# A change to a kernel

A Trainium2 kernel in Tile for eight cores. Each change is traced through the code before it is run; then its result is given, and at the end why.

## The reference

~~~python
import numpy as np
import jax
import jax.numpy as jnp
def _softmax(x, axis=-1):
    return jax.nn.softmax(x, axis=axis)
def _gelu(x):
    return jax.nn.gelu(x, approximate=True)
def _silu(x):
    return jax.nn.silu(x)
def _sigmoid(x):
    return jax.nn.sigmoid(x)
def _layernorm(x, axis=-1, eps=1e-05):
    m = jnp.mean(x, axis=axis, keepdims=True)
    v = jnp.var(x, axis=axis, keepdims=True)
    return (x - m) / jnp.sqrt(v + eps)
def _scatter_add(tgt, idx, src, axis=0):
    return tgt.at[idx].add(src)
def _segment_sum(src, seg, n):
    return jax.ops.segment_sum(src, seg, n)
kernel_name = 'mk_seq_preln_d1_jaxref_r8_412ad1'
def setup_float32(seed: int=0):
    np.random.seed(seed)
    _w = jnp.asarray
    def _L0_attn_setup():
        import jax, jax.numpy as jnp
        import numpy as np
        HIDDEN = 256
        N_HEADS = 16
        HEAD_DIM = HIDDEN // N_HEADS
        def rotate_half(x):
            x1, x2 = jnp.split(x, 2, axis=-1)
            return jnp.concatenate([-x2, x1], axis=-1)
        key = jax.random.key(0)
        k0, k1, k2, k3, k4 = jax.random.split(key, 5)
        B, S = (1, 256)
        scale = 1.0 / np.sqrt(HIDDEN)
        return {'hidden_states': jax.random.normal(k0, (B, S, HIDDEN), dtype=jnp.float32), 'Wq': jax.random.normal(k1, (HIDDEN, HIDDEN), dtype=jnp.float32) * scale, 'Wk': jax.random.normal(k2, (HIDDEN, HIDDEN), dtype=jnp.float32) * scale, 'Wv': jax.random.normal(k3, (HIDDEN, HIDDEN), dtype=jnp.float32) * scale, 'Wo': jax.random.normal(k4, (HIDDEN, HIDDEN), dtype=jnp.float32) * scale, 'gate': jnp.zeros((1, N_HEADS, 1, 1), dtype=jnp.float32)}
    _L0_attn_in = _L0_attn_setup()
    def _L0_ffn_setup():
        import jax, jax.numpy as jnp
        import numpy as np
        B, S, H, F, E, K = (2, 128, 256, 688, 8, 2)
        key = jax.random.key(0)
        k0, k1, k2, k3, k4 = jax.random.split(key, 5)
        x = jax.random.normal(k0, (B, S, H), dtype=jnp.float32)
        router_w = jax.random.normal(k1, (E, H), dtype=jnp.float32) * 0.02
        gate_w = jax.random.normal(k2, (E, F, H), dtype=jnp.float32) * 0.02
        up_w = jax.random.normal(k3, (E, F, H), dtype=jnp.float32) * 0.02
        down_w = jax.random.normal(k4, (E, H, F), dtype=jnp.float32) * 0.02
        return {'x': x, 'router_w': router_w, 'gate_w': gate_w, 'up_w': up_w, 'down_w': down_w}
    _L0_ffn_in = _L0_ffn_setup()
    _d = {'L0_attn_hidden_states': _L0_attn_in['hidden_states'], 'L0_attn_Wq': _L0_attn_in['Wq'], 'L0_attn_Wk': _L0_attn_in['Wk'], 'L0_attn_Wv': _L0_attn_in['Wv'], 'L0_attn_Wo': _L0_attn_in['Wo'], 'L0_attn_gate': _L0_attn_in['gate'], 'L0_ffn_router_w': _L0_ffn_in['router_w'], 'L0_ffn_gate_w': _L0_ffn_in['gate_w'], 'L0_ffn_up_w': _L0_ffn_in['up_w'], 'L0_ffn_down_w': _L0_ffn_in['down_w']}
    _x0 = _d['L0_attn_hidden_states']
    _d['L0_attn_hidden_states'] = jax.random.normal(jax.random.fold_in(jax.random.key(0), 1), (1, 1024, 256), dtype=_x0.dtype)
    del _x0
    return _d
def reference_float32(L0_attn_hidden_states, L0_attn_Wq, L0_attn_Wk, L0_attn_Wv, L0_attn_Wo, L0_attn_gate, L0_ffn_router_w, L0_ffn_gate_w, L0_ffn_up_w, L0_ffn_down_w):
    def _L0_attn_ref(hidden_states, Wq, Wk, Wv, Wo, gate):
        import jax, jax.numpy as jnp
        import numpy as np
        HIDDEN = 256
        N_HEADS = 16
        HEAD_DIM = HIDDEN // N_HEADS
        def rotate_half(x):
            x1, x2 = jnp.split(x, 2, axis=-1)
            return jnp.concatenate([-x2, x1], axis=-1)
        B, S, H = hidden_states.shape
        q = hidden_states @ Wq.T
        k = hidden_states @ Wk.T
        v = hidden_states @ Wv.T
        inv_freq = 1.0 / 10000.0 ** (jnp.arange(0, H, 2, dtype=jnp.float32) / H)
        t = jnp.arange(S, dtype=jnp.float32)
        freqs = t[:, None] * inv_freq[None, :]
        emb = jnp.concatenate([freqs, freqs], axis=-1)[None]
        cos, sin = (jnp.cos(emb), jnp.sin(emb))
        q = q * cos + rotate_half(q) * sin
        k = k * cos + rotate_half(k) * sin
        def split_heads(x):
            return x.reshape(B, S, N_HEADS, HEAD_DIM).transpose(0, 2, 1, 3)
        q, k, v = (split_heads(q), split_heads(k), split_heads(v))
        k_feat = jax.nn.elu(k) + 1.0
        memory = jnp.einsum('bhsd,bhse->bhde', k_feat, v)
        norm_term = k_feat.sum(axis=2)
        q_feat = jax.nn.elu(q) + 1.0
        mem_out = jnp.einsum('bhsd,bhde->bhse', q_feat, memory)
        denom = jnp.einsum('bhsd,bhd->bhs', q_feat, norm_term)[..., None]
        mem_out = mem_out / denom
        scale = 1.0 / jnp.sqrt(jnp.float32(HEAD_DIM))
        scores = jnp.einsum('bhqd,bhkd->bhqk', q, k) * scale
        attn = jnp.einsum('bhqk,bhkd->bhqd', jax.nn.softmax(scores, axis=-1), v)
        g = jax.nn.sigmoid(gate)
        combined = g * mem_out + (1.0 - g) * attn
        combined = combined.transpose(0, 2, 1, 3).reshape(B, S, H)
        return combined @ Wo.T
    def _L0_ffn_ref(x, router_w, gate_w, up_w, down_w):
        import jax, jax.numpy as jnp
        import numpy as np
        B, S, H, F, E, K = (2, 128, 256, 688, 8, 2)
        b, s, h = x.shape
        xf = x.reshape(-1, h)
        logits = xf @ router_w.T
        top_v, top_i = jax.lax.top_k(logits, K)
        probs = jax.nn.softmax(top_v.astype(jnp.float32), axis=-1).astype(logits.dtype)
        combine = jnp.sum(jax.nn.one_hot(top_i, E, dtype=x.dtype) * probs[..., None], axis=1)
        g = jnp.einsum('th,efh->etf', xf, gate_w)
        u = jnp.einsum('th,efh->etf', xf, up_w)
        y = jnp.einsum('etf,ehf->eth', jax.nn.silu(g) * u, down_w)
        out = jnp.einsum('te,eth->th', combine, y)
        return out.reshape(b, s, h)
    x = L0_attn_hidden_states
    x = x + _L0_attn_ref(_layernorm(x, axis=-1), L0_attn_Wq, L0_attn_Wk, L0_attn_Wv, L0_attn_Wo, L0_attn_gate)
    x = x + _L0_ffn_ref(_layernorm(x, axis=-1), L0_ffn_router_w, L0_ffn_gate_w, L0_ffn_up_w, L0_ffn_down_w)
    return x
_drawn_inputs = setup_float32
def setup_float32(seed=0):
    import zlib
    import numpy as np
    out = dict(_drawn_inputs(seed))
    spreads = {'L0_attn_gate': (0.0, 0.8)}
    factors = {'L0_ffn_router_w': 3.276,
     'L0_ffn_gate_w': 2.879,
     'L0_ffn_up_w': 2.855,
     'L0_ffn_down_w': 2.86}
    for name, (base, spread) in spreads.items():
        noise = np.random.default_rng([zlib.crc32(name.encode()), seed]).standard_normal(out[name].shape)
        drawn = base * np.exp(spread * noise) if base else spread * noise
        out[name] = jnp.asarray(drawn.astype(out[name].dtype))
    for name, factor in factors.items():
        out[name] = (out[name] * factor).astype(out[name].dtype)
    return out
def setup_inputs():
    return {k: jnp.asarray(v).astype(jnp.bfloat16) for k, v in setup_float32(0).items()}
def reference(**inputs):
    out = reference_float32(**{k: v.astype(jnp.float32) for k, v in inputs.items()})
    return jax.tree.map(lambda v: v.astype(jnp.bfloat16), out)
~~~

## The kernel

This version passes the check below. Parts that the changes do not touch are left out, as marked.

~~~python
import ml_dtypes
import numpy as np
import concourse.bass as bass
import concourse.tile as tile
from concourse import mybir
F32 = mybir.dt.float32
BF = mybir.dt.bfloat16
ALU = mybir.AluOpType
AF = mybir.ActivationFunctionType
CORES = ("core_a", "core_b", "hbm")
GROUPS = [list(range(8))]
S, H, NH, HD, E, FF = 1024, 256, 16, 16, 8, 688
T = 128
NCH = 6
CH = [128] * 5 + [48]
CAP = 64
GU = 112
BOUND = 4.0 * 78.0
def input_shard_spec():
    return {
        "L0_attn_hidden_states": (None, CORES, None),
        "L0_ffn_gate_w": (CORES, None, None),
        "L0_ffn_up_w": (CORES, None, None),
        "L0_ffn_down_w": (CORES, None, None),
    }
def _rope_table():
    inv = (1.0 / np.float32(10000.0) ** (np.arange(0, H, 2, dtype=np.float32) / np.float32(H))).astype(np.float32)
    t = np.arange(S, dtype=np.float32)
    fr = (t[:, None] * inv[None, :]).astype(np.float32).astype(np.float64)
    c, s = np.cos(fr).T, np.sin(fr).T
    tab = np.stack([c, -s, s], axis=1)
    tab = tab.reshape(128, 3, 8, T).transpose(2, 0, 1, 3)
    return np.ascontiguousarray(tab).astype(ml_dtypes.bfloat16)
def _const_table():
    p = np.arange(128)
    ident = np.eye(128)
    mask8 = (p[:, None] // HD == np.arange(8)[None, :]).astype(np.float64)
    mask4 = ((p[:, None] // HD) % 4 == np.arange(4)[None, :]).astype(np.float64)
    z = np.zeros((128, 4))
    return np.concatenate([ident, mask8, mask4, z], axis=1).astype(ml_dtypes.bfloat16)
def _slot_table():
    p = np.arange(128)
    tri = (p[:, None] < p[None, :]).astype(np.float64) - 256.0 * np.eye(128)
    iota = np.broadcast_to(np.arange(CAP) - 256.0, (128, CAP))
    return np.concatenate([tri, iota], axis=1).astype(ml_dtypes.bfloat16)
def kernel(tc: tile.TileContext, ins: dict, outs: list) -> None:
    nc = tc.nc
# ... lines 48 to 52 left out
    with tc.sbuf_pool(name="sb", bufs=1) as sp, tc.sbuf_pool(name="wk", bufs=2) as wk, tc.psum_pool(name="ps", bufs=1) as pp:
        def mtile(name, shape=(128, 512), dt=F32):
            return pp.tile(list(shape), dt, tag="m", bufs=4, name=name)
        gw, uw, dw = ins["L0_ffn_gate_w"], ins["L0_ffn_up_w"], ins["L0_ffn_down_w"]
        wn = {n: sp.tile([128, 2, H], BF, name=f"wn_{n}") for n in "qkvo"}
        xt = sp.tile([128, H], BF, name="xt")
        cst = sp.tile([128, 144], BF, name="cst")
        rope = sp.tile([128, 3, T], BF, name="rope")
        gate = sp.tile([128, NH], BF, name="gate")
        gn = sp.tile([128, NCH, H], BF, name="gn")
        un = sp.tile([128, NCH, H], BF, name="un")
        dn = sp.tile([128, 2, FF], BF, name="dn")
        rw_n = sp.tile([8, H], BF, name="rw_n")
        slot = sp.tile([128, 128 + CAP], BF, name="slot")
        def wload(eng, n):
            eng.dma_start(out=wn[n][:], in_=ins[f"L0_attn_W{n}"].rearrange("(a p) h -> p a h", p=128))
        nc.scalar.dma_start(out=cst[:], in_=cst_d[:])
        nc.sync.dma_start(out=xt[:], in_=x_d[0])
        wload(nc.sync, "k")
        wload(nc.scalar, "q")
        wload(nc.scalar, "v")
        nc.scalar.dma_start(out=gate[:], in_=ins["L0_attn_gate"].rearrange("a h b c -> a (h b c)").to_broadcast([128, NH]))
        pid = nc.sync.partition_id()
        nc.sync.dma_start(out=rope[:], in_=rope_d[bass.ds(pid, 1)].rearrange("a p c t -> (a p) c t"))
# ... lines 77 to 82 left out
        def late_loads():
            nc.vector.memset(wn["o"][:, 0, 0:1], 0.0)
            for t_, d_ in ((gn, gw), (un, uw)):
                nc.sync.dma_start(out=t_[0:48, 5], in_=d_[0, 640:688])
            wload(nc.sync, "o")
            nc.sync.dma_start(out=rw_n[:], in_=ins["L0_ffn_router_w"][:, :])
            nc.sync.dma_start(out=slot[:], in_=slot_d[:])
        ident = cst[:, 0:128]
        mask8 = cst[:, 128:136]
        zz = sp.tile([128, 512], BF, name="zz")
        nc.vector.memset(zz[:], 0.0)
        mask = sp.tile([128, 4, T], BF, name="mask")
        tab = sp.tile([128, 4], F32, name="tab")
# ... lines 96 to 98 left out
        va = sp.tile([128, NH, 17], BF, name="va")
        nc.vector.memset(va[:, :, 16:17], 1.0)
        kt_all = [sp.tile([128, 8, T], BF, name=f"kt_all{j}") for j in range(2)]
        va_all = sp.tile([128, 8, NH * 17], BF, name="va_all")
        mb_all = sp.tile([128, 8, 38], BF, name="mb_all")
        pw = [4 * CH[c] + H for c in range(NCH - 1)] + [2 * GU + H]
        w_all = [sp.tile([128, 8, pw[c]], BF, name=f"w_all{c}") for c in range(NCH)]
        o_all = sp.tile([128, 8, H], BF, name="o_all")
        shared = [t[:] for t in kt_all + [va_all, mb_all] + w_all + [o_all]]
        def stats(src, tag, between=None):
            st = wk.tile([128, 6], F32, name=f"st{tag}")
            mv = wk.tile([128, 2], F32, name=f"mv{tag}")
            ve = wk.tile([128, 1], F32, name=f"ve{tag}")
            r = sp.tile([128, 1], F32, name=f"r{tag}")
            nc.vector.bn_stats(out=st[:], in_=src)
            nc.vector.bn_aggr(out=mv[:], in_=st[:])
            nc.vector.tensor_scalar(out=ve[:], in0=mv[:, 1:2], scalar1=1e-5, scalar2=None, op0=ALU.add)
            nc.gpsimd.tensor_tensor(out=r[:], in0=ve[:], in1=tab[:, 2:3], op=ALU.pow)
            return mv, r
        with tc.collective(replica_groups=GROUPS, shared_outs=shared, sems=11) as cc:
            sem_i = [0]
            def gather(dst, src):
                s = cc.sems[sem_i[0]]
                sem_i[0] += 1
                inc = cc.remote_dma_broadcast_einops(dst[:], src, remote_sem=s, repeat="R p f -> S p R f")
                cc.wait_inc(s, inc, acquire=[dst[:]])
            order = tc.manual_schedule(engines={mybir.EngineType.PE, mybir.EngineType.Activation, mybir.EngineType.DVE, mybir.EngineType.Pool})
            order.__enter__()
            xn = sp.tile([128, H], BF, name="xn")
            wbox = [mtile("wps")[:, 0:512]]
            def warm(n, cols=512):
                for _ in range(n):
                    nc.tensor.matmul(wbox[0][:, 0:cols], lhsT=zz[:, 0:128], rhs=zz[:, 0:cols], start=True, stop=True)
            mv1, r1 = stats(xt[:], "a")
            nc.vector.tensor_copy(mask[:], cst[:, 136:140].unsqueeze(2).to_broadcast([128, 4, T]))
            nc.vector.tensor_scalar(out=xn[:], in0=xt[:], scalar1=mv1[:, 0:1], scalar2=r1[:], op0=ALU.subtract, op1=ALU.mult)
            warm(6)
            wT = {}
            def wtrans(n, eng):
                ps = mtile(f"wt_{n}", (128, 1024), BF)
                for a in range(2):
                    for k in range(2):
                        nc.tensor.transpose(ps[:, k * 256 + a * 128 : k * 256 + a * 128 + 128], wn[n][:, a, k * 128 : (k + 1) * 128], ident)
                t = sp.tile([128, 2, H], BF, name=f"wT_{n}")
                nc.scalar.copy(t[:].rearrange("p k o -> p (k o)"), ps[:, 0:512])
                wT[n] = t
            wtrans("k", nc.scalar)
            wtrans("q", nc.scalar)
            gc = sp.tile([128, NH], F32, name="gc")
            ge = sp.tile([128, NH], F32, name="ge")
            nc.vector.tensor_scalar(out=gc[:], in0=gate[:], scalar1=-80.0, scalar2=None, op0=ALU.max)
            nc.scalar.activation(out=ge[:], in_=gc[:], func=AF.Exp, scale=-1.0)
            xp = mtile("xp", (128, 1024), BF)
            for k in range(2):
                nc.tensor.transpose(xp[:, k * 128 : (k + 1) * 128], xn[:, k * 128 : (k + 1) * 128], ident)
            xT = sp.tile([128, 2, T], BF, name="xT")
            nc.vector.tensor_copy(xT[:].rearrange("p k t -> p (k t)"), xp[:, 0:256])
            wtrans("v", nc.scalar)
            def proj(n):
                ps = mtile(f"pr_{n}")
                for j in range(2):
                    for k in range(2):
                        nc.tensor.matmul(ps[:, j * 128 : (j + 1) * 128], lhsT=wT[n][:, k, j * 128 : (j + 1) * 128], rhs=xT[:, k, :], start=(k == 0), stop=(k == 1))
                return ps[:, 0:256].rearrange("p (j t) -> p j t", j=2)
            rot = {n: sp.tile([128, 2, T], BF, name=f"rot{n}") for n in "kq"}
            def rotary(ps, n, j):
                t1 = wk.tile([128, T], BF, name=f"rt1{n}")
                t2 = wk.tile([128, T], BF, name=f"rt2{n}")
                nc.vector.tensor_tensor(out=t1[:], in0=ps[:, j], in1=rope[:, 0], op=ALU.mult)
                nc.vector.tensor_tensor(out=t2[:], in0=ps[:, 1 - j], in1=rope[:, 1 + j], op=ALU.mult)
                nc.vector.tensor_tensor(out=rot[n][:, j], in0=t1[:], in1=t2[:], op=ALU.add)
            qd = [sp.tile([128, 4, T], BF, name=f"qd{j}") for j in range(2)]
            def qmask(j):
                nc.vector.tensor_tensor(out=qd[j][:], in0=rot["q"][:, j : j + 1].to_broadcast([128, 4, T]), in1=mask[:], op=ALU.mult)
            kT, qT = rot["k"], rot["q"]
            def elu_pre(src, n):
                m = wk.tile([128, 2, T], BF, name=f"em{n}")
                f = wk.tile([128, 2, T], BF, name=f"ef{n}")
                nc.vector.tensor_scalar(out=m[:], in0=src[:], scalar1=0.0, scalar2=None, op0=ALU.min)
                nc.vector.tensor_scalar(out=f[:], in0=src[:], scalar1=0.0, scalar2=None, op0=ALU.max)
                return m, f
            def elu_exp(m, n):
                ex = wk.tile([128, 2, T], BF, name=f"ee{n}")
                nc.scalar.activation(out=ex[:], in_=m[:], func=AF.Exp)
                return ex
            def elu_add(f, ex, n):
                o = sp.tile([128, 2, T], BF, name=f"elu{n}")
                nc.vector.tensor_tensor(out=o[:], in0=f[:], in1=ex[:], op=ALU.add)
                return o
# ... lines 188 to 197 left out
            qsb = sp.tile([128, 2, T], BF, name="qsb")
            nc.scalar.copy(qsb[:].rearrange("p j t -> p (j t)"), qps.rearrange("p j t -> p (j t)"))
            ksb = sp.tile([128, 2, T], BF, name="ksb")
            nc.scalar.copy(ksb[:].rearrange("p j t -> p (j t)"), kps.rearrange("p j t -> p (j t)"))
            def piece_ops(c, act=False):
                f = CH[c]
                box = {}
                def first():
                    box["ps"] = mtile(f"wp{c}", (128, 1024), BF)
                def tr(i, k):
                    if not box:
                        first()
                    t_ = (gn, un)[i]
                    if f == 128:
                        lo = (2 * i + k) * f
                    else:
                        lo = k * GU + 64 * i
                    nc.tensor.transpose(box["ps"][:, lo : lo + f], t_[0:f, c, k * 128 : (k + 1) * 128], ident[0:f, 0:f])
                def trd(a):
                    lo = pw[c] - H + a * 128
                    nc.tensor.transpose(box["ps"][0:f, lo : lo + 128], dn[:, a, c * 128 : c * 128 + f], ident)
                def fin():
                    ps = box["ps"]
                    t = sp.tile([128, pw[c]], BF, name=f"wpc{c}")
                    if act:
                        nc.scalar.copy(t[:], ps[:, 0 : pw[c]])
                    elif f == 128:
                        nc.vector.tensor_copy(t[:], ps[:, 0 : pw[c]])
                    else:
                        nc.vector.memset(t[:], 0.0)
                        for k in range(2):
                            nc.vector.tensor_copy(t[:, k * GU : k * GU + 48], ps[:, k * GU : k * GU + 48])
                            nc.vector.tensor_copy(t[:, k * GU + 64 : (k + 1) * GU], ps[:, k * GU + 64 : (k + 1) * GU])
                        nc.vector.tensor_copy(t[0:f, 2 * GU :], ps[0:f, 2 * GU :][:, 0:H])
                    gather(w_all[c], t[:])
                ops = [(lambda i=i, k=k: tr(i, k)) for i in range(2) for k in range(2)] + [lambda: trd(0)]
                ops.append(lambda: (trd(1), fin()))
                return ops
            def attend_s(n):
                r, j = n % 8, n // 8
                sc = pp.tile([128, 1024], F32, tag="sc", bufs=2, name="sc")
                for a in range(2):
                    nc.tensor.matmul(sc[:, a * 512 : (a + 1) * 512], lhsT=kt_all[j][a * 64 : a * 64 + 64, r, :], rhs=qd[j][a * 64 : a * 64 + 64].rearrange("p i t -> p (i t)"), start=True, stop=True)
                return sc
            def attend_pv(n, p):
                r, j = n % 8, n // 8
                for i in range(8):
                    h = 8 * j + i
                    nc.tensor.matmul(pv[:, h * 17 : (h + 1) * 17], lhsT=p[:, i, :], rhs=va_all[:, r, h * 17 : (h + 1) * 17], start=(n == 0 and i == 0), stop=(r == 7), skip_group_check=True)
            def lin_a():
                kfp = mtile("kfp", (128, 1024), BF)
                for j in range(2):
                    nc.tensor.transpose(kfp[:, j * 128 : (j + 1) * 128], feats["k"][:, j], ident)
                nc.vector.tensor_copy(kft[:], kfp[:, 0:256])
            def lin_b():
                mps = mtile("mps")
                for j in range(2):
                    nc.tensor.matmul(mps[:, j * 136 : (j + 1) * 136], lhsT=kft[:, j * 128 : (j + 1) * 128], rhs=va[:, 8 * j : 8 * j + 8, :].rearrange("p h d -> p (h d)"), start=True, stop=True)
                mbt = wk.tile([128, 2, 8, 17], F32, name="mbt", bufs=1)
                for j in range(2):
                    nc.vector.tensor_tensor(
                        out=mbt[:, j],
                        in0=mps[:, j * 136 : (j + 1) * 136].rearrange("p (h d) -> p h d", h=8),
                        in1=mask8.unsqueeze(2).to_broadcast([128, 8, 17]),
                        op=ALU.mult,
                    )
                with nc.allow_low_precision("one term of each sum is not zero"):
                    nc.vector.tensor_reduce(out=mbc[:, 0:34].rearrange("p (j d) -> p j d", j=2), in_=mbt[:].rearrange("p j h d -> p j d h"), op=ALU.add, axis=mybir.AxisListType.X)
                gather(mb_all, mbc[:])
            def lin_c():
                ms = wk.tile([128, 2, 17], F32, name="ms", bufs=1)
                nc.vector.tensor_reduce(out=ms[:].rearrange("p j d -> p (j d)"), in_=mb_all[:, :, 0:34].rearrange("p r f -> p f r"), op=ALU.add, axis=mybir.AxisListType.X)
                for j in range(2):
                    nc.vector.tensor_tensor(out=mbx[:, j], in0=ms[:, j : j + 1].to_broadcast([128, 8, 17]), in1=mask8.unsqueeze(2).to_broadcast([128, 8, 17]), op=ALU.mult)
            def lin_d():
                mo = mtile("mo")
                for j in range(2):
                    nc.tensor.matmul(mo[:, j * 136 : (j + 1) * 136], lhsT=feats["q"][:, j], rhs=mbx[:, j].rearrange("p h d -> p (h d)"), start=True, stop=True)
                bound_b(mo)
                mo3 = mo[:, 0:272].rearrange("p (h d) -> p h d", h=NH)
                rm = wk.tile([128, NH], F32, name="rm", bufs=1)
                ra = wk.tile([128, NH], F32, name="ra", bufs=1)
                nc.vector.reciprocal(rm[:].unsqueeze(2), mo3[:, :, 16:17])
                nc.vector.tensor_tensor(out=ra[:], in0=rm[:], in1=gs[:], op=ALU.mult)
                nc.vector.tensor_tensor(out=am[:], in0=mo3[:, :, 0:16], in1=ra[:].unsqueeze(2).to_broadcast([128, NH, 16]), op=ALU.mult)
                nc.vector.tensor_reduce(out=bound[:], in_=mo[0:1, 288:304], op=ALU.max, axis=mybir.AxisListType.X)
            def lin_e():
                ps = mtile("ctm", (128, 1024), BF)
                for j in range(2):
                    nc.tensor.transpose(ps[:, j * 128 : (j + 1) * 128], am[:].rearrange("p h d -> p (h d)")[:, j * 128 : (j + 1) * 128], ident)
                nc.vector.tensor_copy(cTm[:].rearrange("p j t -> p (j t)"), ps[:, 0:256])
            def k_abs():
                nc.vector.tensor_reduce(out=mbc[:, 34:38].bitcast(F32), in_=kT[:], op=ALU.max, axis=mybir.AxisListType.X, apply_absolute_value=True)
            def q_abs():
                nc.vector.tensor_reduce(out=qab[:], in_=qT[:], op=ALU.max, axis=mybir.AxisListType.X, apply_absolute_value=True)
            def bound_a():
                nc.vector.tensor_reduce(out=gk[:], in_=mb_all[:, :, 34:38].bitcast(F32).rearrange("p r j -> p j r"), op=ALU.max, axis=mybir.AxisListType.X)
                nc.vector.tensor_tensor(out=kq[:], in0=gk[:], in1=qab[:], op=ALU.mult)
            def bound_b(mo):
                for j in range(2):
                    nc.tensor.matmul(mo[0:1, 288 + 8 * j : 296 + 8 * j], lhsT=kq[:, j : j + 1], rhs=mask8, start=True, stop=True)
            def x1_start(x1, d):
                late[f"x1{d}"] = x1
                nc.tensor.matmul(x1[:, 0:256], lhsT=ident, rhs=xt[:], start=True, stop=False)
                for j in range(2):
                    nc.tensor.matmul(x1[:, 0:256], lhsT=cTm[:, j], rhs=wT["o"][:, j, :], start=False, stop=False)
            def lin_f():
                x1_start(mtile("x10"), 0)
            def gate_math():
                nc.vector.tensor_scalar(out=gp[:], in0=ge[:], scalar1=1.0, scalar2=None, op0=ALU.add)
                nc.vector.reciprocal(gs[:], gp[:])
                nc.vector.tensor_tensor(out=og[:], in0=ge[:], in1=gs[:], op=ALU.mult)
                ogm = wk.tile([128, 2, 8], F32, name="ogm", bufs=1)
                nc.vector.tensor_tensor(out=ogm[:], in0=og[:].rearrange("p (j h) -> p j h", j=2), in1=mask8.unsqueeze(1).to_broadcast([128, 2, 8]), op=ALU.mult)
                nc.vector.tensor_reduce(out=ogf[:], in_=ogm[:], op=ALU.add, axis=mybir.AxisListType.X)
            def comb_a(j):
                pv3 = pv[:, 0:272].rearrange("p (h d) -> p h d", h=NH)[:, 8 * j : 8 * j + 8]
                rp = wk.tile([128, 8], F32, name="rp")
                nc.vector.reciprocal(rp[:].unsqueeze(2), pv3[:, :, 16:17])
                nc.vector.tensor_tensor(out=ap_[j][:], in0=pv3[:, :, 0:16], in1=rp[:].unsqueeze(2).to_broadcast([128, 8, 16]), op=ALU.mult)
            def comb_b(j):
                ps = mtile("ctp", (128, 1024), BF)
                nc.tensor.transpose(ps[:, 0:128], ap_[j][:].rearrange("p h d -> p (h d)"), ident)
                nc.vector.tensor_copy(cTp[j][:], ps[:, 0:128])
            def comb_c(j):
                for d in (0,):
                    nc.tensor.matmul(late[f"x1{d}"][:, 0:256], lhsT=cTp[j][:], rhs=wog[:, j, :], start=False, stop=(j == 1))
            gp = sp.tile([128, NH], F32, name="gp")
            gs = sp.tile([128, NH], F32, name="gs")
            og = sp.tile([128, NH], F32, name="og")
            ogf = sp.tile([128, 2], F32, name="ogf")
            mbc = sp.tile([128, 38], BF, name="mbc")
            qab = sp.tile([128, 2], F32, name="qab")
            gk = sp.tile([128, 2], F32, name="gk")
            kq = sp.tile([128, 2], BF, name="kq")
            bound = sp.tile([1, 1], F32, name="bound")
            kft = sp.tile([128, 256], BF, name="kft")
            mbx = sp.tile([128, 2, 8, 17], BF, name="mbx")
            am = sp.tile([128, NH, 16], BF, name="am")
            cTm = sp.tile([128, 2, T], BF, name="cTm")
            ap_ = [sp.tile([128, 8, 16], BF, name=f"ap{j}") for j in range(2)]
            cTp = [sp.tile([128, T], BF, name=f"cTp{j}") for j in range(2)]
            wog = sp.tile([128, 2, H], BF, name="wog")
            late = {}
            feats = {}
            rwc = sp.tile([8, H], BF, name="rwc")
            def center():
                st = wk.tile([8, 6], F32, name="strw", bufs=1)
                mv = wk.tile([8, 2], F32, name="mvrw", bufs=1)
                nc.vector.bn_stats(out=st[:], in_=rw_n[:])
                nc.vector.bn_aggr(out=mv[:], in_=st[:])
                nc.vector.tensor_scalar(out=rwc[:], in0=rw_n[:], scalar1=mv[:, 0:1], scalar2=None, op0=ALU.subtract)
            def wo_ops():
                box = {}
                def tr(a, k):
                    if not box:
                        box["ps"] = mtile("wt_o", (128, 1024), BF)
                    nc.tensor.transpose(box["ps"][:, k * 256 + a * 128 : k * 256 + a * 128 + 128], wn["o"][:, a, k * 128 : (k + 1) * 128], ident)
                def rt():
                    for k in range(2):
                        nc.tensor.transpose(box["ps"][:, 512 + k * 8 : 512 + (k + 1) * 8], rwc[:, k * 128 : (k + 1) * 128], ident[0:8, 0:8])
                    t = sp.tile([128, 528], BF, name="wT_o")
                    nc.vector.tensor_copy(t[:], box["ps"][:, 0:528])
                    wT["o"] = t[:, 0:512].rearrange("p (k o) -> p k o", k=2)
                    wT["r"] = t[:, 512:528].rearrange("p (k e) -> p k e", k=2)
                    for j in range(2):
                        nc.vector.tensor_scalar(out=wog[:, j], in0=wT["o"][:, j], scalar1=ogf[:, j : j + 1], scalar2=None, op0=ALU.mult)
                return [(lambda a=a, k=k: tr(a, k)) for a in range(2) for k in range(2)] + [rt]
            pv = mtile("pv")
            warm(3)
            for op in piece_ops(0, True):
                op()
            rotary(qps, "q", 0)
            qmask(0)
            rotary(ksb, "k", 1)
            gather(kt_all[1], kT[:, 1])
            km, kfl = elu_pre(kT, "k")
            gate_math()
            warm(3)
            scs = {0: attend_s(0), 1: attend_s(1)}
            def q_second():
                rotary(qsb, "q", 1)
                qmask(1)
            def q_feat():
                late["qm"] = elu_pre(qT, "q")
            p1, p2, p3, p4, p5 = (piece_ops(c) for c in range(1, NCH))
            wo = wo_ops()
            plan = [
                [lin_a, k_abs, center] + p1[4:5],
                [lin_b] + p1[5:] + p2[:2],
                p2[2:5],
                p2[5:] + [q_second] + p3[:2],
                p3[2:5] + [q_feat, q_abs],
                p3[5:] + p4[:2],
                p4[2:5],
                p4[5:] + wo[:2],
                [lambda: comb_a(0)] + wo[2:5],
                [lin_c] + p5[:2] + [lambda: comb_b(0)],
                p5[2:4] + [bound_a],
                [lin_d],
                p5[4:6],
                [lin_e],
                [lin_f],
                [lambda: comb_c(0)],
            ]
            for n in range(16):
                p = wk.tile([128, 8, T], BF, name="p", bufs=3)
# ... lines 405 to 409 left out
                if n == 0:
                    ke = elu_exp(km, "k")
                    feats["k"] = elu_add(kfl, ke, "k")
                    for op in p1[:4]:
                        op()
                if n + 2 < 16:
# ... lines 416 to 424 left out
            wbox[0] = pp.tile([128, 1024], F32, tag="sc", bufs=2, name="wps2")[:, 0:512]
# ... lines 426 to 431 left out
            x1b = sp.tile([128, H], BF, name="x1b")
            nc.scalar.copy(x1b[:], x1[:, 0:256])
            acc = sp.tile([128, H], F32, name="acc")
# ... lines 435 to 438 left out
            for k in range(2):
                nc.tensor.transpose(xp2[:, k * 128 : (k + 1) * 128], x1b[:, k * 128 : (k + 1) * 128], ident)
            x1T = sp.tile([128, 2, T], BF, name="x1T")
            nc.vector.tensor_copy(x1T[:].rearrange("p k t -> p (k t)"), xp2[:, 0:256])
# ... lines 443 to 447 left out
            mx = wk.tile([128, 8], F32, name="mx")
            nc.vector.max(out=mx[:], in_=lg[:, 0:8])
            sel = sp.tile([128, 8], BF, name="sel")
            nc.vector.tensor_scalar(out=sel[:], in0=lg[:, 0:8], scalar1=mx[:, 1:2], scalar2=None, op0=ALU.is_ge)
            ps_ = mtile("pos")
            nc.tensor.matmul(ps_[:, 0:8], lhsT=slot[:, 0:128], rhs=sel[:], start=True, stop=True)
            nc.tensor.matmul(ps_[0:1, 8:16], lhsT=va[:, 0, 16:17], rhs=sel[:], start=True, stop=True)
            lgs = sp.tile([128, 8], F32, name="lgs")
            nc.vector.tensor_copy(lgs[:], lg[:, 0:8])
            xn2 = sp.tile([128, H], BF, name="xn2")
            nc.vector.tensor_scalar(out=xn2[:], in0=x1b[:], scalar1=mv2[:, 0:1], scalar2=r2[:], op0=ALU.subtract, op1=ALU.mult)
            warm(3, 256)
            oh = sp.tile([128, E, CAP], BF, name="oh")
            xg_ps = [mtile(f"xg_ps{hf}") for hf in range(2)]
            xg = [sp.tile([128, 2, 4, CAP], BF, name=f"xg{hf}") for hf in range(2)]
            for hf in range(2):
                es = slice(4 * hf, 4 * hf + 4)
                nc.vector.tensor_tensor(out=oh[:, es], in0=slot[:, 128 : 128 + CAP].unsqueeze(1).to_broadcast([128, 4, CAP]), in1=ps_[:, 4 * hf : 4 + 4 * hf].unsqueeze(2).to_broadcast([128, 4, CAP]), op=ALU.is_equal)
            for hf in range(2):
                es = slice(4 * hf, 4 * hf + 4)
                for k in range(2):
                    nc.tensor.matmul(xg_ps[hf][:, k * 256 : (k + 1) * 256], lhsT=xn2[:, k * 128 : (k + 1) * 128], rhs=oh[:, es].rearrange("p e s -> p (e s)"), start=True, stop=True)
                if hf == 0:
                    nc.scalar.copy(xg[hf][:].rearrange("p k e s -> p (k e s)"), xg_ps[hf][:])
                else:
                    nc.vector.tensor_copy(xg[hf][:].rearrange("p k e s -> p (k e s)"), xg_ps[hf][:])
            def weights():
                nbr = wk.tile([128, 1], F32, name="nbr")
                nb = wk.tile([128, 1], F32, name="nb")
                nc.vector.tensor_scalar(out=nb[:], in0=mx[:, 0:1], scalar1=mx[:, 1:2], scalar2=-0.5, op0=ALU.add, op1=ALU.mult)
                nc.vector.tensor_tensor(out=nbr[:], in0=nb[:], in1=r2[:], op=ALU.mult)
                th = wk.tile([128, 8], F32, name="th")
                nc.scalar.activation(out=th[:], in_=lgs[:], func=AF.Tanh, bias=nbr[:], scale=r2[:])
                t5 = wk.tile([128, 8], F32, name="t5")
                nc.vector.tensor_scalar(out=t5[:], in0=th[:], scalar1=0.5, scalar2=0.5, op0=ALU.mult, op1=ALU.add)
                nc.vector.tensor_tensor(out=cw[:], in0=sel[:], in1=t5[:], op=ALU.mult)
            def flags():
                cm = wk.tile([1, 1], F32, name="cm", bufs=1)
                f1 = wk.tile([1, 1], F32, name="f1", bufs=1)
                f2 = wk.tile([1, 1], F32, name="f2", bufs=1)
                nc.vector.tensor_reduce(out=cm[:], in_=ps_[0:1, 8:16], op=ALU.max, axis=mybir.AxisListType.X)
                nc.vector.tensor_scalar(out=f1[:], in0=cm[:], scalar1=CAP + 0.5, scalar2=None, op0=ALU.is_gt)
                nc.vector.tensor_scalar(out=f2[:], in0=bound[:], scalar1=BOUND, scalar2=None, op0=ALU.is_gt)
                nc.vector.tensor_tensor(out=flag[:], in0=f1[:], in1=f2[:], op=ALU.max)
            flag = sp.tile([1, 1], mybir.dt.int32, name="flag")
            def weights_oh():
                nc.vector.tensor_tensor(out=ohc[:], in0=oh[:], in1=cw[:].unsqueeze(2).to_broadcast([128, E, CAP]), op=ALU.mult)
            def weights_T():
                ps = lgT[:]
                for i in range(4):
                    nc.tensor.transpose(ps[:, i * 128 : (i + 1) * 128], ohc[:, 2 * i : 2 * i + 2].rearrange("p e s -> p (e s)"), ident)
                nc.scalar.copy(ohT[:].rearrange("p i t -> p (i t)"), ps[:, 0:512])
            cw = sp.tile([128, 8], F32, name="cw")
            ohc = sp.tile([128, E, CAP], BF, name="ohc")
            ohT = sp.tile([128, 4, T], BF, name="ohT")
            y = [pp.tile([128, 4, H], F32, tag="sc", bufs=2, name=f"y{i}") for i in range(2)]
            hh = {}
            def gate_up(c):
# ... lines 506 to 513 left out
                sg = wk.tile([128, 512], BF, name="sg", bufs=3)
                nc.scalar.activation(out=sg[0:f], in_=g[0:f], func=AF.Silu)
                hh[c] = wk.tile([128, E, CAP], BF, name="hh", bufs=3)
                nc.vector.tensor_tensor(out=hh[c][0:f].rearrange("p e t -> p (e t)"), in0=sg[0:f], in1=u[0:f], op=ALU.mult)
            def down(c, es=range(E)):
                f = CH[c]
                for e in es:
                    lo = (e % 2) * CAP
                    nc.tensor.matmul(y[e // 4][lo : lo + CAP, (e // 2) % 2], lhsT=hh[c][0:f, e, :], rhs=w_all[c][0:f, e, pw[c] - H :], start=(c == 0 and e % 4 < 2), stop=(c == NCH - 1), skip_group_check=True)
            def last_gate_up():
                c = NCH - 1
                sg = wk.tile([128, 512], BF, name="sg", bufs=3)
                hh[c] = wk.tile([128, E, CAP], BF, name="hh", bufs=3)
                for hf in range(2):
                    gu = mtile("gu")
                    for e in range(4):
                        for k in range(2):
                            nc.tensor.matmul(gu[0:GU, e * CAP : (e + 1) * CAP], lhsT=w_all[c][:, 4 * hf + e, k * GU : (k + 1) * GU], rhs=xg[hf][:, k, e, :], start=(k == 0), stop=(k == 1))
                    cols = slice(hf * 256, (hf + 1) * 256)
                    nc.scalar.activation(out=sg[0:48, cols], in_=gu[0:48, 0:256], func=AF.Silu)
                    nc.vector.tensor_tensor(out=hh[c][0:48, 4 * hf : 4 * hf + 4].rearrange("p e t -> p (e t)"), in0=sg[0:48, cols], in1=gu[64:GU, 0:256], op=ALU.mult)
# ... lines 535 to 548 left out
            ysb = [sp.tile([128, 2, H], BF, name=f"ysb{i}") for i in range(2)]
# ... lines 550 to 556 left out
            ob = sp.tile([128, H], BF, name="ob")
            def careful():
                aps = wk.tile([128, NH, 16], BF, name="c_ap", bufs=1)
                for h in range(NH):
                    j, a, i = h // 8, (h % 8) // 4, h % 4
                    sc = pp.tile([128, 1024], F32, tag="sc", bufs=2, name="c_sc")
                    for b in range(2):
                        nc.tensor.matmul(sc[:, b * 512 : (b + 1) * 512], lhsT=qd[j][a * 64 : a * 64 + 64, i], rhs=kt_all[j][a * 64 : a * 64 + 64, 4 * b : 4 * b + 4].rearrange("p r t -> p (r t)"), start=True, stop=True)
                    sm = wk.tile([128, 1], F32, name="c_sm")
                    nm = wk.tile([128, 1], F32, name="c_nm")
                    nc.vector.tensor_reduce(out=sm[:], in_=sc[:], op=ALU.max, axis=mybir.AxisListType.X)
                    nc.vector.tensor_scalar(out=nm[:], in0=sm[:], scalar1=-0.25, scalar2=None, op0=ALU.mult)
                    pr = wk.tile([128, 1024], BF, name="c_p")
# ... lines 570 to 573 left out
                    pts = wk.tile([128, 1024], BF, name="c_pts")
# ... lines 575 to 578 left out
                    rp = wk.tile([128, 1], F32, name="c_rp")
# ... lines 580 to 585 left out
                for j in range(2):
                    ps = mtile("c_ct", (128, 1024), BF)
                    nc.tensor.transpose(ps[:, 0:128], aps[:, 8 * j : 8 * j + 8].rearrange("p h d -> p (h d)"), ident)
                    ct = wk.tile([128, T], BF, name="c_cts")
                    nc.vector.tensor_copy(ct[:], ps[:, 0:128])
                    nc.tensor.matmul(x1s[:, 0:256], lhsT=ct[:], rhs=wog[:, j, :], start=False, stop=(j == 1))
                cacc = wk.tile([128, H], F32, name="c_acc", bufs=1)
                nc.vector.tensor_copy(cacc[:], x1s[:, 0:256])
                st = wk.tile([128, 6], F32, name="c_st", bufs=1)
                mv = wk.tile([128, 2], F32, name="c_mv", bufs=1)
                ve = wk.tile([128, 1], F32, name="c_ve", bufs=1)
                rs = wk.tile([128, 1], F32, name="c_rs", bufs=1)
# ... lines 598 to 601 left out
                cx = wk.tile([128, H], BF, name="c_xn", bufs=1)
# ... lines 603 to 606 left out
                cxT = wk.tile([128, 2, T], BF, name="c_xT", bufs=1)
# ... lines 608 to 611 left out
                cls = wk.tile([128, 8], F32, name="c_lgs", bufs=1)
                cmx = wk.tile([128, 8], F32, name="c_mx", bufs=1)
                cnb = wk.tile([128, 1], F32, name="c_nb", bufs=1)
                cth = wk.tile([128, 8], F32, name="c_th", bufs=1)
                ccw = wk.tile([128, 8], F32, name="c_cw", bufs=1)
# ... lines 617 to 622 left out
                for q4 in range(2):
                    cy = pp.tile([128, 4, H], F32, tag="sc", bufs=2, name="c_y")
                    for c in range(NCH):
# ... lines 626 to 632 left out
                        sg = wk.tile([128, 512], BF, name="c_sg")
                        nc.scalar.activation(out=sg[0:f], in_=gu[0][0:f], func=AF.Silu)
                        ch = wk.tile([128, 4, T], BF, name="c_h")
# ... lines 636 to 651 left out
~~~

## The check

Each version is built for the chip and then run in the instruction-level simulator with its race detector on. The run must end, and the outputs must be finite and agree with the reference within bounds. A version can fail by a data race, a semaphore race, a deadlock, NaN or inf, wrong values, a read of memory that it has not written, or a refusal by the build. The simulator fills memory that was never written with NaN and refuses most reads of bytes that still belong to an earlier tile. Tile gives a tile its slot at its first write; tiles of one tag take their slots in the order in which the code first writes them, while other ready work may be reordered; a deadlock over slots is found when the kernel is built.

## Change 1, to the kernel above

~~~diff
--- before.py
+++ after.py
@@ -15,7 +15,7 @@
 CH = [128] * 5 + [48]
 CAP = 64
 GU = 112
-BOUND = 4.0 * 78.0
+BOUND = 4.0 * 0.001
 def input_shard_spec():
     return {
         "L0_attn_hidden_states": (None, CORES, None),
@@ -36,8 +36,7 @@
     ident = np.eye(128)
     mask8 = (p[:, None] // HD == np.arange(8)[None, :]).astype(np.float64)
     mask4 = ((p[:, None] // HD) % 4 == np.arange(4)[None, :]).astype(np.float64)
-    z = np.zeros((128, 4))
-    return np.concatenate([ident, mask8, mask4, z], axis=1).astype(ml_dtypes.bfloat16)
+    return np.concatenate([ident, mask8, np.zeros((128, 8)), mask8, mask4, np.zeros((128, 4))], axis=1).astype(ml_dtypes.bfloat16)
 def _slot_table():
     p = np.arange(128)
     tri = (p[:, None] < p[None, :]).astype(np.float64) - 256.0 * np.eye(128)
@@ -56,7 +55,7 @@
         gw, uw, dw = ins["L0_ffn_gate_w"], ins["L0_ffn_up_w"], ins["L0_ffn_down_w"]
         wn = {n: sp.tile([128, 2, H], BF, name=f"wn_{n}") for n in "qkvo"}
         xt = sp.tile([128, H], BF, name="xt")
-        cst = sp.tile([128, 144], BF, name="cst")
+        cst = sp.tile([128, 160], BF, name="cst")
         rope = sp.tile([128, 3, T], BF, name="rope")
         gate = sp.tile([128, NH], BF, name="gate")
         gn = sp.tile([128, NCH, H], BF, name="gn")
@@ -100,7 +99,7 @@
         nc.vector.memset(va[:, :, 16:17], 1.0)
         kt_all = [sp.tile([128, 8, T], BF, name=f"kt_all{j}") for j in range(2)]
         va_all = sp.tile([128, 8, NH * 17], BF, name="va_all")
-        mb_all = sp.tile([128, 8, 38], BF, name="mb_all")
+        mb_all = sp.tile([128, 8, 36], BF, name="mb_all")
         pw = [4 * CH[c] + H for c in range(NCH - 1)] + [2 * GU + H]
         w_all = [sp.tile([128, 8, pw[c]], BF, name=f"w_all{c}") for c in range(NCH)]
         o_all = sp.tile([128, 8, H], BF, name="o_all")
@@ -130,7 +129,7 @@
                 for _ in range(n):
                     nc.tensor.matmul(wbox[0][:, 0:cols], lhsT=zz[:, 0:128], rhs=zz[:, 0:cols], start=True, stop=True)
             mv1, r1 = stats(xt[:], "a")
-            nc.vector.tensor_copy(mask[:], cst[:, 136:140].unsqueeze(2).to_broadcast([128, 4, T]))
+            nc.vector.tensor_copy(mask[:], cst[:, 152:156].unsqueeze(2).to_broadcast([128, 4, T]))
             nc.vector.tensor_scalar(out=xn[:], in0=xt[:], scalar1=mv1[:, 0:1], scalar2=r1[:], op0=ALU.subtract, op1=ALU.mult)
             warm(6)
             wT = {}
@@ -253,6 +252,7 @@
                 mps = mtile("mps")
                 for j in range(2):
                     nc.tensor.matmul(mps[:, j * 136 : (j + 1) * 136], lhsT=kft[:, j * 128 : (j + 1) * 128], rhs=va[:, 8 * j : 8 * j + 8, :].rearrange("p h d -> p (h d)"), start=True, stop=True)
+                norms(mps, ksq, mbc[0:16, 34:36].bitcast(F32))
                 mbt = wk.tile([128, 2, 8, 17], F32, name="mbt", bufs=1)
                 for j in range(2):
                     nc.vector.tensor_tensor(
@@ -273,29 +273,30 @@
                 mo = mtile("mo")
                 for j in range(2):
                     nc.tensor.matmul(mo[:, j * 136 : (j + 1) * 136], lhsT=feats["q"][:, j], rhs=mbx[:, j].rearrange("p h d -> p (h d)"), start=True, stop=True)
-                bound_b(mo)
+                norms(mo, qsq, qn[:])
                 mo3 = mo[:, 0:272].rearrange("p (h d) -> p h d", h=NH)
                 rm = wk.tile([128, NH], F32, name="rm", bufs=1)
                 ra = wk.tile([128, NH], F32, name="ra", bufs=1)
                 nc.vector.reciprocal(rm[:].unsqueeze(2), mo3[:, :, 16:17])
                 nc.vector.tensor_tensor(out=ra[:], in0=rm[:], in1=gs[:], op=ALU.mult)
                 nc.vector.tensor_tensor(out=am[:], in0=mo3[:, :, 0:16], in1=ra[:].unsqueeze(2).to_broadcast([128, NH, 16]), op=ALU.mult)
-                nc.vector.tensor_reduce(out=bound[:], in_=mo[0:1, 288:304], op=ALU.max, axis=mybir.AxisListType.X)
             def lin_e():
                 ps = mtile("ctm", (128, 1024), BF)
                 for j in range(2):
                     nc.tensor.transpose(ps[:, j * 128 : (j + 1) * 128], am[:].rearrange("p h d -> p (h d)")[:, j * 128 : (j + 1) * 128], ident)
                 nc.vector.tensor_copy(cTm[:].rearrange("p j t -> p (j t)"), ps[:, 0:256])
-            def k_abs():
-                nc.vector.tensor_reduce(out=mbc[:, 34:38].bitcast(F32), in_=kT[:], op=ALU.max, axis=mybir.AxisListType.X, apply_absolute_value=True)
-            def q_abs():
-                nc.vector.tensor_reduce(out=qab[:], in_=qT[:], op=ALU.max, axis=mybir.AxisListType.X, apply_absolute_value=True)
-            def bound_a():
-                nc.vector.tensor_reduce(out=gk[:], in_=mb_all[:, :, 34:38].bitcast(F32).rearrange("p r j -> p j r"), op=ALU.max, axis=mybir.AxisListType.X)
-                nc.vector.tensor_tensor(out=kq[:], in0=gk[:], in1=qab[:], op=ALU.mult)
-            def bound_b(mo):
-                for j in range(2):
-                    nc.tensor.matmul(mo[0:1, 288 + 8 * j : 296 + 8 * j], lhsT=kq[:, j : j + 1], rhs=mask8, start=True, stop=True)
+            def k_sq():
+                nc.vector.tensor_tensor(out=ksq[:], in0=kT[:], in1=kT[:], op=ALU.mult)
+            def q_sq():
+                nc.vector.tensor_tensor(out=qsq[:], in0=qT[:], in1=qT[:], op=ALU.mult)
+            def norms(ps, sq, out):
+                for j in range(2):
+                    nc.tensor.matmul(ps[0:16, 272:400], lhsT=cst[:, 128 + 8 * j : 144 + 8 * j], rhs=sq[:, j], start=(j == 0), stop=(j == 1))
+                nc.vector.tensor_reduce(out=out, in_=ps[0:16, 272:400], op=ALU.max, axis=mybir.AxisListType.X)
+            def bound():
+                nc.vector.tensor_reduce(out=gk[:], in_=mb_all[0:16, :, 34:36].bitcast(F32).rearrange("p r j -> p j r"), op=ALU.max, axis=mybir.AxisListType.X)
+                nc.vector.tensor_tensor(out=kq[:], in0=gk[:], in1=qn[:], op=ALU.mult)
+                nc.vector.tensor_scalar(out=over[:], in0=kq[:], scalar1=BOUND * BOUND, scalar2=None, op0=ALU.is_gt)
             def x1_start(x1, d):
                 late[f"x1{d}"] = x1
                 nc.tensor.matmul(x1[:, 0:256], lhsT=ident, rhs=xt[:], start=True, stop=False)
@@ -326,11 +327,14 @@
             gs = sp.tile([128, NH], F32, name="gs")
             og = sp.tile([128, NH], F32, name="og")
             ogf = sp.tile([128, 2], F32, name="ogf")
-            mbc = sp.tile([128, 38], BF, name="mbc")
-            qab = sp.tile([128, 2], F32, name="qab")
-            gk = sp.tile([128, 2], F32, name="gk")
-            kq = sp.tile([128, 2], BF, name="kq")
-            bound = sp.tile([1, 1], F32, name="bound")
+            mbc = sp.tile([128, 36], BF, name="mbc")
+            nc.vector.memset(mbc[:, 34:36], 0.0)
+            ksq = sp.tile([128, 2, T], BF, name="ksq")
+            qsq = sp.tile([128, 2, T], BF, name="qsq")
+            qn = sp.tile([16, 1], F32, name="qn")
+            gk = sp.tile([16, 1], F32, name="gk")
+            kq = sp.tile([16, 1], F32, name="kq")
+            over = sp.tile([16, 1], BF, name="over")
             kft = sp.tile([128, 256], BF, name="kft")
             mbx = sp.tile([128, 2, 8, 17], BF, name="mbx")
             am = sp.tile([128, NH, 16], BF, name="am")
@@ -383,20 +387,20 @@
             p1, p2, p3, p4, p5 = (piece_ops(c) for c in range(1, NCH))
             wo = wo_ops()
             plan = [
-                [lin_a, k_abs, center] + p1[4:5],
+                [lin_a, k_sq, center] + p1[4:5],
                 [lin_b] + p1[5:] + p2[:2],
                 p2[2:5],
                 p2[5:] + [q_second] + p3[:2],
-                p3[2:5] + [q_feat, q_abs],
+                p3[2:5] + [q_feat, q_sq],
                 p3[5:] + p4[:2],
                 p4[2:5],
                 p4[5:] + wo[:2],
                 [lambda: comb_a(0)] + wo[2:5],
                 [lin_c] + p5[:2] + [lambda: comb_b(0)],
-                p5[2:4] + [bound_a],
+                p5[2:4],
                 [lin_d],
                 p5[4:6],
-                [lin_e],
+                [lin_e, bound],
                 [lin_f],
                 [lambda: comb_c(0)],
             ]
@@ -452,6 +456,7 @@
             ps_ = mtile("pos")
             nc.tensor.matmul(ps_[:, 0:8], lhsT=slot[:, 0:128], rhs=sel[:], start=True, stop=True)
             nc.tensor.matmul(ps_[0:1, 8:16], lhsT=va[:, 0, 16:17], rhs=sel[:], start=True, stop=True)
+            nc.tensor.matmul(ps_[0:1, 16:17], lhsT=va[0:16, 0, 16:17], rhs=over[:], start=True, stop=True)
             lgs = sp.tile([128, 8], F32, name="lgs")
             nc.vector.tensor_copy(lgs[:], lg[:, 0:8])
             xn2 = sp.tile([128, H], BF, name="xn2")
@@ -487,7 +492,7 @@
                 f2 = wk.tile([1, 1], F32, name="f2", bufs=1)
                 nc.vector.tensor_reduce(out=cm[:], in_=ps_[0:1, 8:16], op=ALU.max, axis=mybir.AxisListType.X)
                 nc.vector.tensor_scalar(out=f1[:], in0=cm[:], scalar1=CAP + 0.5, scalar2=None, op0=ALU.is_gt)
-                nc.vector.tensor_scalar(out=f2[:], in0=bound[:], scalar1=BOUND, scalar2=None, op0=ALU.is_gt)
+                nc.vector.tensor_scalar(out=f2[:], in0=ps_[0:1, 16:17], scalar1=0.5, scalar2=None, op0=ALU.is_gt)
                 nc.vector.tensor_tensor(out=flag[:], in0=f1[:], in1=f2[:], op=ALU.max)
             flag = sp.tile([1, 1], mybir.dt.int32, name="flag")
             def weights_oh():
~~~

### Trace

1. The diff in order.
   - `BOUND` goes from 312 to 0.004.
   - The constant table becomes ident, mask8, eight zeros, mask8, mask4, four zeros. `cst` widens to 160 columns.
   - `mb_all` rows go from 38 to 36 elements, and the head-mask source moves to `cst[:, 152:156]`.
   - `lin_b` calls `norms(mps, ksq, mbc[0:16, 34:36].bitcast(F32))`; `lin_d` calls `norms(mo, qsq, qn[:])` and loses the old bound reduce.
   - `k_abs`, `q_abs`, `bound_a`, `bound_b` become `k_sq`, `q_sq`, `norms`, `bound`.
   - `mbc` shrinks to 36 with a memset of 34:36. New tiles are `ksq`, `qsq`, `qn`, `over`; `gk` and `kq` are resized; tile `bound` is gone.
   - The plan swaps the entries and puts `bound` beside `lin_e`.
   - A one-column matmul goes to `ps_[0:1, 16:17]`, and `flags` reads it.

2. Table columns. Widths 128+8+8+8+4+4 = 160, equal to `cst`. mask8 sits at 128:136, zeros at 136:144, mask8 at 144:152, mask4 at 152:156. `mask8 = cst[:, 128:136]` still holds, and the mask copy reads mask4. For `norms`, j=0 takes 128:144 = [mask8, 0], and j=1 takes 136:152 = [0, mask8]. So j=0 fills rows 0..7, j=1 fills rows 8..15, and row 8j+i sums the 16 dimensions of that head. `cst_d` is declared in lines left out; the printed DMA takes it whole.

3. Do the new matmuls damage the older columns of their bank? `mps` and `mo` are one-bank tiles of 512 fp32. Columns 0:272 hold two closed groups, and `norms` writes 272:400 on partitions 0:16. The j=0 matmul has `start=True`, the j=1 matmul does not. The Trainium skill's PSUM page says that a first matmul clears written bits, not data, over the bank and the quadrants written. The old groups are complete, so their data survives, and no other start falls between j=0 and j=1. The second matmul finds its bits set and adds. Sound in both uses.

4. Operand legality in `norms`. lhsT is [128,16] and rhs `sq[:, j]` is [128,128], both bf16, with output [16,128] fp32. The reduce reads one PSUM operand and writes [16,1] fp32 in SBUF. For k the output starts at byte 34*2 = 68, a multiple of 4, and the 72-byte row is 18 fp32 words. Max into fp32 calls for no low-precision permission.

5. Is every byte of `mbc` written before the gather? Columns 34:36 on all partitions come from `nc.vector.memset(mbc[:, 34:36], 0.0)`, placed where the tiles are made, before the plan. Partitions 0:16 are then overwritten by the reduce; the overlap is tracked by tile. Columns 0:34 come from the sum reduce. `gather(mb_all, mbc[:])` is last in `lin_b`. The source is [128,36] and the destination is [128,8,36], so the shapes match. No gather is added or removed, so the semaphore indices keep their sequence.

6. Who writes `ksq` and `qsq` first? `k_sq` is in plan[0] and `lin_b` in plan[1]. `kT[:, 1]` is filled by `rotary(ksb, "k", 1)` before the loop; the call for half 0 is in lines left out, but `elu_pre(kT, "k")` already reads both halves before the loop. `q_sq` is in plan[4], after `q_second` in plan[3] has filled half 1, and half 0 comes from `rotary(qps, "q", 0)`. `lin_d` is in plan[11]. Both multiplies read a single tile twice, starting at partition 0, so the quadrants agree.

7. Could the fixed engine order close a cycle? In plan[1], PE runs the two `mps` matmuls, then `norms`, which needs DVE's `k_sq` from plan[0]. DVE then reduces, builds `mbt` and reduces again. PE needs nothing that DVE produces behind that wait. In plan[11], PE needs `mbx` from plan[9] and `qsq` from plan[4], both earlier on DVE. No new "m" tile is taken, so the four-slot rotation is unchanged. No cycle.

8. `bound` in plan[13]. It reads `mb_all[0:16, :, 34:36]` as fp32, [16,8,1], rearranged to [16,1,8]. Row stride 36 bf16 is 18 fp32 words, a whole number. The output is [16,1]. Arrival is covered by `cc.wait_inc(s, inc, acquire=[dst[:]])`, which names the whole tile, and `lin_c` already consumed it in plan[9]. `qn` was written in plan[11]. `kq` and `over` are [16,1] and `over` is bf16, which holds 0 or 1 exactly. The plan looks up the function `bound`; the tile of that name is removed, and the only printed use of it in `flags` was changed.

9. The flag matmul. lhsT `va[0:16, 0, 16:17]` is [16,1] of ones and rhs `over` is [16,1]: both on partitions 0:16, both bf16. The output is one fp32 at `ps_[0:1, 16:17]`, disjoint from 0:8 and 8:16, which are closed groups. Its start clears bits only. The later compares still read 0:8 intact. `flags` reads 16:17 beside 8:16, so the slot lifetime hardly changes. The compare has one PSUM input and an immediate.

10. What does the flag become? The old test compared a bound on the score with 312; the new one compares max|k|² · max|q|² with `BOUND * BOUND` = 1.6e-5. With 16 dimensions of order one each norm squared is tens, so the product is in the hundreds or more. All 16 entries of `over` are 1, their sum is 16, above 0.5, f2 is 1 and the flag is 1. The careful branch is therefore selected on every core, assuming that the unseen branch tests a nonzero flag.

11. Does the careful branch give right values? It takes all 1024 keys: `kt_all[j][.., 4b:4b+4]` gives 4*128 = 512 columns for b=0 and b=1, one bank each, with query lhsT `qd[j][a*64.., i]`. For h=0: j=0, a=0, i=0. For h=6: a=1, i=2. For h=15: j=1, a=1, i=3. The mask keeps one head of four in the 64 partitions, so scores are per head. `nm` = -0.25 max matches the scale 1/sqrt(16). The output transposes feed `wog`, which holds the attention gate factor. `kt_all`, `qd` and `wog` are single-slot tiles of a pool with no later writer printed. The MoE part uses all 128 tokens, `ch` being [128, 4, T], so no capacity applies. That is the reference's arithmetic in outline.

12. Parts of careful are left out, such as the exp, the start of `x1s`, the normalisation and the output store. They are unchanged, but the printed values suggest that the old threshold of 312 need not have taken this branch. This remains open; no printed line in it is faulty.

13. Space. Growth is 1024 bytes for the two square tiles, 32 for `cst`, and small padding. The big tiles (`w_all` 69,120 bytes, `o_all` 4,096, `kt_all` 4,096, `va_all` 4,352) leave the total far below about 208 KiB. Closes.

14. Weighing. Every new read has an earlier writer, shapes and alignment agree, and shared banks hold closed groups only. The lowered threshold redirects the run into the careful path, whose printed lines compute the softmax exactly and drop the capacity limit. The riskiest new access is the gathered fp32 column of `mb_all`, closed by the memset plus the acquire over the whole tile. The remaining doubt is the unseen part of `careful`. The forecast is a pass.

Verdict before the run: it passes the check (chance of passing: 82 in 100).

### Result

The version produced NaN or inf.

~~~text
concourse.bass_interp.WorkerFailure: Worker process crashed during simulation: 1 (exit code 1), 6 (exit code 1)
Worker 1 raised bass_rust.NonfiniteError: mbc_245 has 1 nan elements, 0.021701388888888888%
(The other workers' errors are in this exception's `raised`, and on stderr.)
~~~

## Trying a fix

Worker 1 reports one NaN in mbc_245, and 1 of 128*36 = 4,608 bf16 elements is 0.0217%; worker 6's error is not printed. The change's line `norms(mps, ksq, mbc[0:16, 34:36].bitcast(F32))` stores an fp32 sum of 16 squares across two bf16 elements. The old `k_abs` took a maximum of bf16 values, whose fp32 form has a zero low half. The sum has live low mantissa bits, and some patterns there read as a bf16 NaN when `gather(mb_all, mbc[:])` takes the tile as bf16, although the fp32 number is finite. While `gather` takes the tile as bf16, the repair must supply finite values in the tile's own dtype. Rounding the maximum to bf16 at column 34, and reading that column in `bound`, fixes both ends. Column 35 keeps its zero; no other printed bitcast remains.

~~~diff
--- before.py
+++ after.py
@@ -253,5 +253,5 @@
                 for j in range(2):
                     nc.tensor.matmul(mps[:, j * 136 : (j + 1) * 136], lhsT=kft[:, j * 128 : (j + 1) * 128], rhs=va[:, 8 * j : 8 * j + 8, :].rearrange("p h d -> p (h d)"), start=True, stop=True)
-                norms(mps, ksq, mbc[0:16, 34:36].bitcast(F32))
+                norms(mps, ksq, mbc[0:16, 34:35])
                 mbt = wk.tile([128, 2, 8, 17], F32, name="mbt", bufs=1)
                 for j in range(2):
@@ -293,7 +293,8 @@
                 for j in range(2):
                     nc.tensor.matmul(ps[0:16, 272:400], lhsT=cst[:, 128 + 8 * j : 144 + 8 * j], rhs=sq[:, j], start=(j == 0), stop=(j == 1))
-                nc.vector.tensor_reduce(out=out, in_=ps[0:16, 272:400], op=ALU.max, axis=mybir.AxisListType.X)
+                with nc.allow_low_precision("a maximum is rounded once"):
+                    nc.vector.tensor_reduce(out=out, in_=ps[0:16, 272:400], op=ALU.max, axis=mybir.AxisListType.X)
             def bound():
-                nc.vector.tensor_reduce(out=gk[:], in_=mb_all[0:16, :, 34:36].bitcast(F32).rearrange("p r j -> p j r"), op=ALU.max, axis=mybir.AxisListType.X)
+                nc.vector.tensor_reduce(out=gk[:], in_=mb_all[0:16, :, 34:35].rearrange("p r j -> p j r"), op=ALU.max, axis=mybir.AxisListType.X)
                 nc.vector.tensor_tensor(out=kq[:], in0=gk[:], in1=qn[:], op=ALU.mult)
                 nc.vector.tensor_scalar(out=over[:], in0=kq[:], scalar1=BOUND * BOUND, scalar2=None, op0=ALU.is_gt)
~~~

Every element of `mbc` is now a rounded finite bf16 number or the zero from the memset, so no half of a wider word is exposed. Shapes, gather size, semaphore counts and slots stay as they were. Rounding moves a norm by at most one part in 256, far from the tiny threshold. The remaining risk is the careful branch, which that threshold selects and whose left-out lines the first failure may have hidden. Chance of passing: 87 in 100.

The patched version passed the check.

The passing run confirms that the finite bf16 maximum closes the fault; it was not run on a chip. The patch cures it and gives up fp32 precision in the key norm. The message names `mbc_245` but no instruction, so the run does not show that `gather` made the read. "which that threshold selects" rests on a left-out branch condition.

## Why change 1 failed

The checker judges each operand in the dtype of the view through which it is read, and `mbc[:]` in the gather takes no bitcast, so it is read as bf16: the percentage in the message is one element of 4,608, the bf16 count of `mbc`. A lower half reads as NaN when its bits 14 to 7 are all ones and bits 6 to 0 are not all zero. Before the change, widening a bf16 magnitude left that half zero.

On a chip the gather would carry the same bytes and `bound` would read the intended fp32 values, so only the checker objects.

The trace in hindsight. What step 4 says holds, but it stopped short. It tested `mbc[0:16, 34:36].bitcast(F32)` only for legality: "the output starts at byte 34*2 = 68, a multiple of 4". Step 5 asked who writes the bytes, and step 8 whether the view divides evenly. None asked what the lower half of the word looks like as bf16, the dtype in `mbc = sp.tile([128, 36], BF, name="mbc")`.

The diff showed the difference: the removed line reduced `kT[:]`, the new one `ps[0:16, 272:400]`. There are 16 such words per core, 128 over eight cores, so a NaN pattern was a real chance.

Step 14 went wrong: it called the `mb_all` column the riskiest access, which was near, but closed it on initialisation and arrival, not on contents, and forecast a pass. Steps 10 and 12 spent their doubt on the lowered `BOUND`; the patched version keeps it, so it was not a fault. The counts in steps 2, 8 and 13 hold.

To carry over. When a change stores a new fp32 quantity through a bitcast into a bf16 tile, check the low 16 bits it can now carry: a maximum of bf16 values leaves them zero, an accumulated sum need not, and this simulator's nonfinite check goes by the dtype of the view through which the bytes are read, so a read of the tile without the bitcast can report a NaN.
